# Clearing the sorted-token DRAM buffer up front instead of padding each expert's end after routing

A Trainium2 kernel in raw Bass, reviewed for correctness before it was run.

## The reference

~~~python
import numpy as np
import jax
import jax.numpy as jnp
def _softmax(x, axis=-1):
    return jax.nn.softmax(x, axis=axis)
def _gelu(x):
    return jax.nn.gelu(x, approximate=True)
def _silu(x):
    return jax.nn.silu(x)
def _sigmoid(x):
    return jax.nn.sigmoid(x)
def _layernorm(x, axis=-1, eps=1e-05):
    m = jnp.mean(x, axis=axis, keepdims=True)
    v = jnp.var(x, axis=axis, keepdims=True)
    return (x - m) / jnp.sqrt(v + eps)
def _scatter_add(tgt, idx, src, axis=0):
    return tgt.at[idx].add(src)
def _segment_sum(src, seg, n):
    return jax.ops.segment_sum(src, seg, n)
kernel_name = 'mk_decoder_postln_d1_seqx_r8_6158b8'
def setup_inputs(seed: int=0):
    np.random.seed(seed)
    _w = jnp.asarray
    def _rec_inputs():
        import jax
        import jax.numpy as jnp
        _rk = jax.random.key(seed)
        x = -0.0002928 + 1 * jax.random.normal(jax.random.fold_in(_rk, 1), (32, 64, 128), jnp.float32)
        _lenS = 64 - jax.random.randint(jax.random.fold_in(_rk, 7), (32,), 0, max(1, 64 // 4) + 1, jnp.int32)
        _lenS2 = 64 - jax.random.randint(jax.random.fold_in(_rk, 8), (32,), 0, max(1, 64 // 4) + 1, jnp.int32)
        _ctx_1024P = jax.random.normal(jax.random.fold_in(_rk, 11), (32, 16, 128), jnp.float32)
        _ctx_1024c = jax.random.dirichlet(jax.random.fold_in(_rk, 511), 0.3 * jnp.ones((16,), jnp.float32), (32, 64))
        _ctx_1024t = jnp.einsum('bsk,bkd->bsd', _ctx_1024c, _ctx_1024P)
        _ctx_1024t = _ctx_1024t * jax.lax.rsqrt(jnp.mean(jnp.square(_ctx_1024t)) + 1e-12) * 0.953939
        ctx_1024 = -1.39393e-06 + 0.999914 * (_ctx_1024t + 0.3 * jax.random.normal(jax.random.fold_in(_rk, 611), (32, 64, 128), jnp.float32))
        return (x, ctx_1024)
    x, ctx_1024 = _rec_inputs()
    def _L0_attn_setup():
        import jax, jax.numpy as jnp
        import numpy as np
        NUM_HEADS = 16
        CHUNK_SIZE = 64
        NEG_INF = -1000000000.0
        def chunk_mask(seq_len, chunk_size):
            idx = jnp.arange(seq_len)
            cid = idx // chunk_size
            future = idx[None, :] > idx[:, None]
            diff_chunk = cid[None, :] != cid[:, None]
            return future & diff_chunk
        key = jax.random.key(seed)
        k1, k2, k3 = jax.random.split(key, 3)
        S, B, E = (256, 2, 128)
        x = jax.random.normal(k1, (S, B, E), dtype=jnp.float32)
        in_proj_w = jax.random.normal(k2, (3 * E, E), dtype=jnp.float32) * E ** (-0.5)
        in_proj_b = jnp.zeros((3 * E,), dtype=jnp.float32)
        out_proj_w = jax.random.normal(k3, (E, E), dtype=jnp.float32) * E ** (-0.5)
        out_proj_b = jnp.zeros((E,), dtype=jnp.float32)
        return {'x': x, 'in_proj_w': in_proj_w, 'in_proj_b': in_proj_b, 'out_proj_w': out_proj_w, 'out_proj_b': out_proj_b}
    _L0_attn_all = _L0_attn_setup()
    _L0_attn_in = {k: v for k, v in _L0_attn_all.items() if k in ('in_proj_w', 'in_proj_b', 'out_proj_w', 'out_proj_b')}
    del _L0_attn_all
    def _L0_xattn_setup():
        import jax, jax.numpy as jnp
        import numpy as np
        N, T, HID, H = (2, 256, 128, 16)
        D = HID // H
        key = jax.random.key(seed)
        ks = jax.random.split(key, 11)
        s = 1.0 / np.sqrt(HID)
        return {'q': jax.random.normal(ks[0], (N, T, HID), jnp.float32), 'k': jax.random.normal(ks[1], (N, T, HID), jnp.float32), 'v': jax.random.normal(ks[2], (N, T, HID), jnp.float32), 'Wq': jax.random.normal(ks[3], (HID, HID), jnp.float32) * s, 'bq': jnp.zeros((HID,), jnp.float32), 'Wk': jax.random.normal(ks[4], (HID, HID), jnp.float32) * s, 'bk': jnp.zeros((HID,), jnp.float32), 'Wv': jax.random.normal(ks[5], (HID, HID), jnp.float32) * s, 'bv': jnp.zeros((HID,), jnp.float32), 'Wo': jax.random.normal(ks[6], (HID, HID), jnp.float32) * s, 'bo': jnp.zeros((HID,), jnp.float32)}
    _L0_xattn_all = _L0_xattn_setup()
    _L0_xattn_in = {k: v for k, v in _L0_xattn_all.items() if k in ('Wq', 'bq', 'Wk', 'bk', 'Wv', 'bv', 'Wo', 'bo')}
    del _L0_xattn_all
    def _L0_ffn_setup():
        import jax, jax.numpy as jnp
        import numpy as np
        D_MODEL = 128
        D_FF = 512
        NUM_M = 2
        E_ROUTER = 8 * NUM_M - 1
        D_FF_R = D_FF // NUM_M
        TOP_K = NUM_M * 2 - 1
        B, T = (2, 256)
        def _expert_stack(x, W1, b1, W2, b2):
            h = jax.nn.gelu(jnp.einsum('btd,edf->ebtf', x, W1) + b1[:, None, None, :], approximate=False)
            return jnp.einsum('ebtf,efd->ebtd', h, W2) + b2[:, None, None, :]
        key = jax.random.key(seed)
        ks = jax.random.split(key, 12)
        s = lambda fan_in: 1.0 / np.sqrt(fan_in)
        x = jax.random.normal(ks[0], (B, T, D_MODEL), dtype=jnp.float32)
        sW1 = jax.random.uniform(ks[1], (1, D_MODEL, D_FF), jnp.float32, -s(D_MODEL), s(D_MODEL))
        sb1 = jax.random.uniform(ks[2], (1, D_FF), jnp.float32, -s(D_MODEL), s(D_MODEL))
        sW2 = jax.random.uniform(ks[3], (1, D_FF, D_MODEL), jnp.float32, -s(D_FF), s(D_FF))
        sb2 = jax.random.uniform(ks[4], (1, D_MODEL), jnp.float32, -s(D_FF), s(D_FF))
        rW1 = jax.random.uniform(ks[5], (E_ROUTER, D_MODEL, D_FF_R), jnp.float32, -s(D_MODEL), s(D_MODEL))
        rb1 = jax.random.uniform(ks[6], (E_ROUTER, D_FF_R), jnp.float32, -s(D_MODEL), s(D_MODEL))
        rW2 = jax.random.uniform(ks[7], (E_ROUTER, D_FF_R, D_MODEL), jnp.float32, -s(D_FF_R), s(D_FF_R))
        rb2 = jax.random.uniform(ks[8], (E_ROUTER, D_MODEL), jnp.float32, -s(D_FF_R), s(D_FF_R))
        gW = jax.random.uniform(ks[9], (D_MODEL, E_ROUTER), jnp.float32, -s(D_MODEL), s(D_MODEL))
        gb = jax.random.uniform(ks[10], (E_ROUTER,), jnp.float32, -s(D_MODEL), s(D_MODEL))
        return {'x': x, 'sW1': sW1, 'sb1': sb1, 'sW2': sW2, 'sb2': sb2, 'rW1': rW1, 'rb1': rb1, 'rW2': rW2, 'rb2': rb2, 'gW': gW, 'gb': gb}
    _L0_ffn_all = _L0_ffn_setup()
    _L0_ffn_in = {k: v for k, v in _L0_ffn_all.items() if k in ('sW1', 'sb1', 'sW2', 'sb2', 'rW1', 'rb1', 'rW2', 'rb2', 'gW', 'gb')}
    del _L0_ffn_all
    return {'x': x, 'ctx_1024': ctx_1024, 'L0_attn_in_proj_w': _L0_attn_in['in_proj_w'], 'L0_attn_in_proj_b': _L0_attn_in['in_proj_b'], 'L0_attn_out_proj_w': _L0_attn_in['out_proj_w'], 'L0_attn_out_proj_b': _L0_attn_in['out_proj_b'], 'L0_xattn_Wq': _L0_xattn_in['Wq'], 'L0_xattn_bq': _L0_xattn_in['bq'], 'L0_xattn_Wk': _L0_xattn_in['Wk'], 'L0_xattn_bk': _L0_xattn_in['bk'], 'L0_xattn_Wv': _L0_xattn_in['Wv'], 'L0_xattn_bv': _L0_xattn_in['bv'], 'L0_xattn_Wo': _L0_xattn_in['Wo'], 'L0_xattn_bo': _L0_xattn_in['bo'], 'L0_ffn_sW1': _L0_ffn_in['sW1'], 'L0_ffn_sb1': _L0_ffn_in['sb1'], 'L0_ffn_sW2': _L0_ffn_in['sW2'], 'L0_ffn_sb2': _L0_ffn_in['sb2'], 'L0_ffn_rW1': _L0_ffn_in['rW1'], 'L0_ffn_rb1': _L0_ffn_in['rb1'], 'L0_ffn_rW2': _L0_ffn_in['rW2'], 'L0_ffn_rb2': _L0_ffn_in['rb2'], 'L0_ffn_gW': _L0_ffn_in['gW'], 'L0_ffn_gb': _L0_ffn_in['gb']}
def reference(x, ctx_1024, L0_attn_in_proj_w, L0_attn_in_proj_b, L0_attn_out_proj_w, L0_attn_out_proj_b, L0_xattn_Wq, L0_xattn_bq, L0_xattn_Wk, L0_xattn_bk, L0_xattn_Wv, L0_xattn_bv, L0_xattn_Wo, L0_xattn_bo, L0_ffn_sW1, L0_ffn_sb1, L0_ffn_sW2, L0_ffn_sb2, L0_ffn_rW1, L0_ffn_rb1, L0_ffn_rW2, L0_ffn_rb2, L0_ffn_gW, L0_ffn_gb):
    import jax
    import jax.numpy as jnp
    def _L0_attn_ref(x, in_proj_w, in_proj_b, out_proj_w, out_proj_b):
        import jax, jax.numpy as jnp
        import numpy as np
        NUM_HEADS = 16
        CHUNK_SIZE = 64
        NEG_INF = -1000000000.0
        def chunk_mask(seq_len, chunk_size):
            idx = jnp.arange(seq_len)
            cid = idx // chunk_size
            future = idx[None, :] > idx[:, None]
            diff_chunk = cid[None, :] != cid[:, None]
            return future & diff_chunk
        S, B, E = x.shape
        H = NUM_HEADS
        D = E // H
        qkv = x @ in_proj_w.T + in_proj_b
        q, k, v = jnp.split(qkv, 3, axis=-1)
        q = q.reshape(S, B, H, D)
        k = k.reshape(S, B, H, D)
        v = v.reshape(S, B, H, D)
        scale = 1.0 / jnp.sqrt(jnp.asarray(D, dtype=x.dtype))
        scores = jnp.einsum('sbhd,tbhd->bhst', q * scale, k)
        mask = chunk_mask(S, CHUNK_SIZE)
        scores = jnp.where(mask[None, None, :, :], NEG_INF, scores)
        attn = jax.nn.softmax(scores, axis=-1)
        out = jnp.einsum('bhst,tbhd->sbhd', attn, v).reshape(S, B, E)
        return out @ out_proj_w.T + out_proj_b
    def _L0_xattn_ref(q, k, v, Wq, bq, Wk, bk, Wv, bv, Wo, bo):
        import jax, jax.numpy as jnp
        import numpy as np
        N, T, HID, H = (2, 256, 128, 16)
        D = HID // H
        n, t, _ = q.shape
        qh = (q @ Wq + bq).reshape(n, H, t, D)
        kh = (k @ Wk + bk).reshape(n, H, t, D)
        vh = (v @ Wv + bv).reshape(n, H, t, D)
        scores = jnp.einsum('nhtd,nhsd->nhts', qh, kh) / jnp.sqrt(jnp.float32(HID))
        attn = jax.nn.softmax(scores, axis=1)
        out = jnp.einsum('nhts,nhsd->nhtd', attn, vh).reshape(n, t, H * D)
        return out @ Wo + bo
    def _L0_ffn_ref(x, sW1, sb1, sW2, sb2, rW1, rb1, rW2, rb2, gW, gb):
        import jax, jax.numpy as jnp
        import numpy as np
        D_MODEL = 128
        D_FF = 512
        NUM_M = 2
        E_ROUTER = 8 * NUM_M - 1
        D_FF_R = D_FF // NUM_M
        TOP_K = NUM_M * 2 - 1
        B, T = (2, 256)
        def _expert_stack(x, W1, b1, W2, b2):
            h = jax.nn.gelu(jnp.einsum('btd,edf->ebtf', x, W1) + b1[:, None, None, :], approximate=False)
            return jnp.einsum('ebtf,efd->ebtd', h, W2) + b2[:, None, None, :]
        shared_enc = _expert_stack(x, sW1, sb1, sW2, sb2).sum(0)
        weights = jax.nn.softmax(x @ gW + gb, axis=-1)
        topv, topi = jax.lax.top_k(weights, TOP_K)
        gated = (jax.nn.one_hot(topi, E_ROUTER, dtype=weights.dtype) * topv[..., None]).sum(axis=-2)
        router_out = _expert_stack(x, rW1, rb1, rW2, rb2)
        router_enc = jnp.einsum('ebtd,bte->btd', router_out, gated)
        return shared_enc + router_enc + x
    x = _layernorm(x + _L0_attn_ref(x, L0_attn_in_proj_w, L0_attn_in_proj_b, L0_attn_out_proj_w, L0_attn_out_proj_b), axis=-1)
    x = _layernorm(x + _L0_xattn_ref(x, ctx_1024, ctx_1024, L0_xattn_Wq, L0_xattn_bq, L0_xattn_Wk, L0_xattn_bk, L0_xattn_Wv, L0_xattn_bv, L0_xattn_Wo, L0_xattn_bo), axis=-1)
    x = _layernorm(x + _L0_ffn_ref(x, L0_ffn_sW1, L0_ffn_sb1, L0_ffn_sW2, L0_ffn_sb2, L0_ffn_rW1, L0_ffn_rb1, L0_ffn_rW2, L0_ffn_rb2, L0_ffn_gW, L0_ffn_gb), axis=-1)
    return x
_drawn_inputs = setup_inputs
def setup_inputs(seed=0):
    import zlib
    import numpy as np
    out = dict(_drawn_inputs(seed))
    spreads = {'L0_attn_in_proj_b': (0.0, 0.1),
     'L0_attn_out_proj_b': (0.0, 0.1),
     'L0_xattn_bq': (0.0, 0.712),
     'L0_xattn_bk': (0.0, 0.605),
     'L0_xattn_bv': (0.0, 0.1),
     'L0_xattn_bo': (0.0, 0.1)}
    factors = {'L0_ffn_sb1': 6.415,
     'L0_ffn_sb2': 4.365,
     'L0_ffn_rW1': 2.716,
     'L0_ffn_rb1': 8.0,
     'L0_ffn_rb2': 8.0,
     'L0_ffn_gW': 2.772,
     'L0_ffn_gb': 8.0}
    for name, (base, spread) in spreads.items():
        noise = np.random.default_rng([zlib.crc32(name.encode()), seed]).standard_normal(out[name].shape)
        drawn = base * np.exp(spread * noise) if base else spread * noise
        out[name] = jnp.asarray(drawn.astype(out[name].dtype))
    for name, factor in factors.items():
        out[name] = (out[name] * factor).astype(out[name].dtype)
    return out
~~~

## The kernel before

This version passed the check below.

Parts that the change does not touch are left out, as marked.

~~~python
from contextlib import ExitStack
import concourse.bass as bass
from concourse import mybir
F32 = mybir.dt.float32
I32 = mybir.dt.int32
BF16 = mybir.dt.bfloat16
ALU = mybir.AluOpType
ACT = mybir.ActivationFunctionType
AX_X = mybir.AxisListType.X
P = 128
E = 128
S, B = 32, 64
T = S * B
NG = T // P
NC = 4
D = 8
NP = NG
OCT = 4
PAIRS = 4
EPS = 1e-5
W_Q, W_K, W_V, W_O, X_Q, X_K, X_V, X_O = (i * E for i in range(8))
C_ID = 0
C_HG = 128
C_H4 = 132
C_N2 = 136
C_PAR = 138
C_TRI = 140
C_POS = C_TRI + P
C_BIAS = C_POS + 1
C_END = C_BIAS + 3
R_BO, R_XQ, R_XK, R_XO, R_XV = (i * E for i in range(5))
R_END = 6 * E
NE = 15
FE = 256
NX = NE + 2
TOPK = 3
EW = FE + 2 * E + 2
ROOM = T + P
NT = (TOPK * T + NE * (P - 1)) // P
TABLE = NT + -NT % 4
NL = NC + 2
RUNS = NL * NE
DONE_BY = tuple((4 * P * TOPK * (c + 1) + NE * (P - 1)) // P for c in range(NC))
SOON = (NC - 1) * 4 * TOPK
NB = 8
NS = 5
XW = E + 2
ROWS = NE * ROOM + P
K_IOTA, K_BASE, K_T, K_TP, K_J = 0, NE, 2 * NE, 2 * NE + TABLE, 2 * NE + 2 * TABLE
K_L = K_J + T // P
K_FIRST = K_L + NE * NE
K_RUN = K_FIRST + NE
K_END = K_RUN + RUNS + 1
def build(nc, x_t, x_n, ctx_k, ctx_v, w_pack, c_pack, b_row, e_w, e_b2, g_w, g_b, k_row, dst_rows, out):
    v_scr = nc.dram_tensor("v_scr", [T, E], F32).ap()
    x1_scr = nc.dram_tensor("x1_scr", [T, E], F32).ap()
    x_srt = nc.dram_tensor("x_srt", [ROWS, XW], F32).ap()
    y_tok = nc.dram_tensor("y_tok", [NT * P + TOPK * T, E], F32).ap()
    with ExitStack() as ctx:
        def sb(name, shape, dt=F32):
            return ctx.enter_context(nc.sbuf_tensor(name, shape, dt))
        def sem(name):
            return ctx.enter_context(nc.semaphore(name))
        psum = ctx.enter_context(nc.psum_tensor("psum", [P, 8 * 512], F32))
# ... lines 65 to 96 left out
        rstd2 = sb("rstd2", [P, 2, 4])
        nmean2 = sb("nmean2", [P, 2, 4])
        expert_w = sb("expert_w", [P, NX, EW])
        router_w = sb("router_w", [P, NE])
        router_b = sb("router_b", [P, NE])
        row_consts = sb("row_consts", [P, K_END])
        result_rows = sb("result_rows", [P, NG * TOPK + TABLE], I32)
        tri = sb("tri", [P, P], BF16)
        ones = sb("ones", [P, P], BF16)
        pad = sb("pad", [P, XW])
        route_in = sb("route_in", [P, 4, NE + 8])
        route_exp = sb("route_exp", [P, 4, NE + TOPK])
        chosen = sb("chosen", [P, NG, NE], BF16)
        chosen_sum = sb("chosen_sum", [P, NE])
        carry = sb("carry", [P, NC + 1, NE], BF16)
        y_rows = sb("y_rows", [P, TABLE], I32)
        slot = sb("slot", [P, NG * TOPK], mybir.dt.uint32)
        ends = sb("ends", [P, NE], I32)
        totals = sb("totals", [P, NL, NE])
        more_sum = sb("more_sum", [P, NL + 1, NE])
        run_end = sb("run_end", [P, NL, NE])
        run_over = sb("run_over", [P, RUNS + 2])
        run_data = sb("run_data", [P, 2, RUNS + 1])
        tile_data = sb("tile_data", [P, 32])
        t_data = sb("t_data", [P, 32], I32)
        used_f = sb("used_f", [1, TABLE])
        done_count = sb("done_count", [1, 2])
        t_late = sb("t_late", [1, NB], I32)
        t_landed = sb("t_landed", [1, 2, NB], I32)
        logit_sum = sb("logit_sum", [P, NG])
        top_experts = sb("top_experts", [P, 4, 8], mybir.dt.uint32)
# ... lines 128 to 136 left out
        rstd3 = probs[:, 2, NG * 8:NG * 9]
        nmean3 = probs[:, 2, NG * 9:NG * 10]
        var_eps3 = probs[:, 2, NG * 10:NG * 11]
        newton3 = probs[:, 2, NG * 11:NG * 12]
        selected = probs[:, 0, 0:4 * TOPK * NE].rearrange("p (a b) -> p a b", b=NE)
        one_hot = probs[:, 0, 256:256 + 4 * TOPK * NE].rearrange("p (g k e) -> p g k e", g=4, k=TOPK)
        gates = probs[:, 1, 0:NG * (NE + 1)].rearrange("p (g e) -> p g e", g=NG)
        ctx_room = expert_w[:, 0:6, 0:512]
        ctx_row, kT, v_turned = ctx_room[:, 0:2, :], ctx_room[:, 2:4, :], ctx_room[:, 4:6, :]
        x1T_room = xT
        x1T_out = x1T_room.rearrange("p (o l c t n) -> p c n l t o", o=OCT, l=4, c=NC, t=16, n=2)
        q_heads2 = q_heads_room.rearrange("p (a b h) -> p a b h", a=2, h=4)
        probs2 = k_heads_room[:, 0:3072].rearrange("p (a b) -> p a b", a=3)
        o_rowsT = k_heads_room[:, 3072:4096].rearrange("p (a b) -> p a b", a=2)
        out_cols = turned_room[:, :].rearrange("p (a b) -> p a b", a=2)
        out_rows = v_rows[:, :, :].rearrange("p g e -> p (g e)").rearrange("p (a b) -> p a b", a=2)
        o = NG * TOPK * XW
        q_row = v_blocks_room[:, o:o + 512]
        qT = v_blocks_room[:, o + 512:o + 1536].rearrange("p (a b) -> p a b", a=2)
        payloads = v_blocks_room[:, 0:NG * TOPK * XW].rearrange("p (g k e) -> p g k e", g=NG, k=TOPK)
        x2 = payloads[:, :, 0, 0:E]
        acc = x_rows
# ... lines 159 to 169 left out
        stage = ctx_kv_room[:, 0:NS * EW].rearrange("p (a b) -> p a b", a=NS)
        x_tile = k_heads_room[:, 0:NB * XW].rearrange("p (a b) -> p a b", a=NB)
        o = NB * XW
        x_tileT = k_heads_room[:, o:o + 2 * P].rearrange("p (a b) -> p a b", a=2)
        o += 2 * P
# ... lines 175 to 222 left out
        s_b2 = sem("s_b2")
        s_router_ready = sem("s_router_ready")
        s_x2_turned = sem("s_x2_turned")
        s_x2T = sem("s_x2T")
        s_logits = sem("s_logits")
        s_logits_shifted = sem("s_logits_shifted")
        s_logit_exps = sem("s_logit_exps")
        s_routed = sem("s_routed")
        s_chosen = sem("s_chosen")
        s_ranks = sem("s_ranks")
        s_slots = sem("s_slots")
        s_selected = sem("s_selected")
        s_payload_gates = sem("s_payload_gates")
        s_payloads = sem("s_payloads")
        s_scattered = sem("s_scattered")
        s_ends = sem("s_ends")
        s_filled = sem("s_filled")
        s_late_rows = sem("s_late_rows")
        s_late = sem("s_late")
        s_tables = sem("s_tables")
        s_landed = sem("s_landed")
        s_x_tile = [sem(f"s_x_tile{k}") for k in range(NB)]
        s_tile_turned = sem("s_tile_turned")
        s_x_tileT = sem("s_x_tileT")
# ... lines 247 to 303 left out
        SP = mybir.EngineType.SP
        SCALE1 = float(D) ** -0.5
        SCALE2 = float(E) ** -0.5
        CTX_EARLY = 5
        LAST_BANK = (7, 1, 2, 3)
        NORM_V = 14
        CHAIN_BANK = (5, 4, 5, 4)
        RELOAD_LAG = 9
        RELOAD_LAST = 57
        SUMS_AT = (39, 48, 57)
        ROOTS_AT = 52
        SHARED_TILES = (8, 14, 20, 26)
        SHARED_BANK = (6, 6, 5, 4)
# ... lines 317 to 331 left out
        def _(sp):
# ... lines 333 to 374 left out
            for c in range(2):
                sp.wait_ge(s_x1_stored[c], 16 * NC // 2)
            for c in range(NC):
                for h in range(2):
                    sp.dma_start(x1[:, 4 * c + h:4 * c + 4:2, :],
                                 x1_scr.rearrange("(h q x) e -> h q x e", h=2, q=P)[h][:, 2 * c:2 * c + 2, :]
                                 ).then_inc(s_x1_loaded[c], 16)
            sp.wait_ge(s_k_heads2, OCT)
            sp.wait_ge(s_v_pairs, OCT)
            sp.dma_start(expert_w[:, :, :], e_w.rearrange("x p f -> p x f")).then_inc(s_expert_w, 16)
            sp.wait_ge(s_out_psum, NP)
            sp.dma_start(b2_blocks, e_b2.rearrange("p (h a) -> p h a", h=2)).then_inc(s_b2, 16)
            sp.wait_ge(s_router_ready, 5)
            sp.dma_start(x_srt[NE * ROOM:ROWS, :], pad[:, :]).then_inc(s_filled, 16)
            sp.wait_ge(s_ends, 1)
            for e in range(0, NE, 4):
                k = min(4, NE - e)
                ends_of = nc.values_load_multi_w_load_instructions(
                    ends[0:1, e:e + k], engines=[SP], min_val=0, max_val=NE * ROOM - P,
                    skip_runtime_bounds_check_because="an expert has room for every token")[1]
                for j in range(k):
                    sp.dma_start(x_srt[bass.ds(ends_of[j], P), :], pad[:, :]).then_inc(s_filled, 16)
            def landed_by(n, least):
                return [sp.value_load(t_landed[0:1, n, k:k + 1], min_val=16 * (least // NB), max_val=16 * (TABLE // NB))
                        for k in range(NB)]
            late_rows = 16 * (1 + TOPK * NG - SOON)
            sp.wait_ge(s_late, 1)
            rows_of = [sp.value_load(t_late[0:1, k:k + 1], min_val=16, max_val=late_rows) for k in range(NB)]
            sp.wait_ge(s_tables, 1)
            sp.wait_ge(s_filled, 16 * (NE + 1))
            sp.wait_ge(s_scattered, 16 * (SOON - 1))
            for t in range(NT):
                if t % 4 == 0:
                    row_of = nc.values_load_multi_w_load_instructions(
                        tile_of(t, 0), engines=[SP], min_val=0, max_val=NE * ROOM,
                        skip_runtime_bounds_check_because="the table ends at the last tile's row")[1]
                if t < NB:
                    sp.wait_ge(s_late_rows, rows_of[t])
                else:
# ... lines 414 to 416 left out
                    sp.wait_ge(s_y_rows, (t - NB) // 4 + 1)
                sp.dma_start(x_tile[:, t % NB, :], x_srt[bass.ds(row_of[t % 4], P), :]).then_inc(s_x_tile[t % NB], 16)
                if t == NB - 1:
                    sp.wait_ge(s_landed, 1)
# ... lines 421 to 449 left out
        def _(pe):
# ... lines 451 to 666 left out
            def shared_in(k):
# ... lines 668 to 674 left out
                for a in range(2):
                    pe.matmul(shared_bank(k, a), expert_w[:, NE + h, P * a:P * a + P], x2T[:, 512 * c:512 * c + 512],
                              start=True, stop=True).then_inc(s_shared_psum, 1)
            def shared_out(c, j):
                if j == 0:
                    pe.wait_ge(s_h_shared, 4 * c + 4)
                    pe.wait_ge(s_gatesT, c // 2 + 1)
                    if c == 0:
                        pe.wait_ge(s_b2, 16)
                    if c == 1:
                        pe.wait_ge(s_acc, 1)
                    if c == 2:
                        pe.wait_ge(s_selected, NC - 1)
                    if c == NC - 1:
                        pe.wait_ge(s_ends, 2)
                    pe.matmul(bank[SHARED_BANK[c]][:, :], gatesT[:, c // 2, :], b2_blocks[:, c % 2, :], start=True, stop=False,
                              skip_group_check=True)
                o = bank[SHARED_BANK[c]][:, E * j:E * j + E]
                for k in range(2 * c, 2 * c + 2):
                    for a in range(2):
                        mm = pe.matmul(o, h_shared[c % 2][:, k % 2, a, P * j:P * j + P],
                                       expert_w[:, NE + k % 2, FE + E * a:FE + E * a + E], start=False,
                                       stop=(k % 2 == 1 and a == 1), skip_group_check=True)
                if j == 3:
# ... lines 699 to 896 left out
            def tile_out(t):
                pe.wait_ge(s_h_tile, t + 1)
                if t >= 2:
                    pe.wait_ge(s_y_tile, t - 1)
                for a in range(2):
                    mm = pe.matmul(bank[6 + t % 2][:, 0:E], h_tile[:, t % 2, a, :],
                                   tile_weights(t)[:, FE + E * a:FE + E * a + E], start=(a == 0), stop=(a == 1))
                mm.then_inc(s_tile_out, 1)
            pe.wait_ge(s_h_shared, 4 * NC)
            pe.wait_ge(s_ends, 2)
            pe.wait_ge(s_slots, NC)
            for i in range(NT + 2):
                if i < NT:
                    tile_turned(i)
                if 1 <= i < NT + 1:
                    tile_in(i - 1)
                if i == 2:
                    pe.wait_ge(s_acc, 2)
                    pe.wait_ge(s_gatesT, 2)
# ... lines 916 to 920 left out
        def _(act):
            act.dma_start(consts[:, :], c_pack).then_inc(s_const, 16)
            def q_masked(c):
                act.wait_ge(s_q_proj, c + 1)
                if c >= 2:
                    act.wait_ge(s_scores, 4 * (c - 1))
                first = 4 if c == 0 else 0
                for h in range(4):
                    a = act.activation(q_heads[:, c % 2, first:16, 32 * h:32 * h + 32],
                                       bank[0][:, :].rearrange("p (b s) -> p b s", s=S)[:, first:16, :], ACT.Identity,
                                       bias=bias_q_masked[:, h:h + 1], scale=m_hg[:, h:h + 1])
                a.then_inc(s_q_heads, 1)
# ... lines 933 to 938 left out
                a.then_inc(s_q_start, 1)
            def k_masked(c):
                act.wait_ge(s_k_proj, c + 1)
                if c >= 2:
                    act.wait_ge(s_scores, 4 * (c - 1))
                for h in range(4):
                    a = act.activation(k_heads[:, c % 2, h, :], bank[1][:, :], ACT.Identity, bias=bias_k_masked[:, h:h + 1],
                                       scale=m_h4[:, h:h + 1])
                a.then_inc(s_k_heads, 1)
            def exps(g):
                act.wait_ge(s_shifted, g + 1)
                if g >= 3:
                    act.wait_ge(s_probs_turned, g - 2)
                act.activation(probs[:, g % 3, :], bank[2 + g % 2][:, :], ACT.Exp, scale=SCALE1).then_inc(s_exps, 1)
            def u_out(g):
                act.wait_ge(s_head_psum, g + 1)
                if g >= 2:
                    act.wait_ge(s_attn_proj, g - 1)
                act.activation(head_out[:, g % 2, :], bank[4 + g % 2][:, 0:P], ACT.Identity,
# ... lines 958 to 1047 left out
            def shared_gelu(k):
                for a in range(2):
# ... lines 1050 to 1054 left out
                    act.activation(h_shared[k // 2 % 2][:, k % 2, a, :], shared_bank(k, a), ACT.Gelu,
                                   bias=expert_w[:, NE + k % 2, EW - 2 + a:EW - 1 + a]).then_inc(s_h_shared, 1)
            q_masked_start()
            q_masked(0)
# ... lines 1059 to 1079 left out
            u_out(3)
            v_apart(0)
            exps(8)
            q_masked(3)
            u_out(4)
            u_out(5)
            exps(9)
            exps(10)
            k_masked(3)
            exps(11)
            u_out(6)
            u_out(7)
            exps(12)
            u_out(8)
            v_apart(1)
            exps(13)
            u_out(9)
            x1T_by_octet(0)
            u_out(10)
            exps(14)
            u_out(11)
            exps(15)
            u_out(12)
            x1T_by_octet(1)
            u_out(13)
            u_out(14)
            u_out(15)
            x1T_by_octet(2)
            x1T_by_octet(3)
            k_masked2(2)
            q_masked_first(slice(0, 2))
            q_masked_first(slice(2, 8))
            v_apart(2)
            exps2(0)
            exps2(1)
            q_masked2(1, range(0, 2))
            q_masked2(1, range(2, 4))
            exps2(2)
            exps2(3)
            u2_out(0)
# ... lines 1120 to 1181 left out
            shared_gelu(7)
            def applied3(first, count, half):
                act.wait_ge(s_nmean3, half)
                for g in range(first, first + count):
# ... lines 1186 to 1216 left out
        def _(dve):
            dve.memset(ones[:, :], 1.0).then_inc(s_ones, 1)
            dve.memset(v_blocks[:, 0:B // 4, :].rearrange("p b e -> p (b e)"), 0.0).then_inc(s_v_zero, 1)
            dve.wait_ge(s_const, 16)
            dve.tensor_tensor(bias_q_masked[:, :], m_hg, bias_cols[:, 0:1].broadcast_to([P, 4]), ALU.mult)
            dve.tensor_tensor(bias_k_masked[:, :], m_h4, bias_cols[:, 1:2].broadcast_to([P, 4]), ALU.mult).then_inc(s_prep, 1)
            dve.memset(mean_var2[:, :, :, 2:3], EPS)
            dve.memset(more_sum[:, 0, :], 0.0)
            dve.memset(totals[:, 1, :], 1.0)
            dve.memset(run_over[:, 0:1], 1.0)
            dve.memset(run_over[:, RUNS + 1:RUNS + 2], 0.0)
            dve.memset(run_data[:, 0, RUNS:RUNS + 1], float(NE * ROOM))
            dve.memset(tile_data[:, :], 0.0)
            dve.memset(pad[:, :], 0.0).then_inc(s_router_ready, 1)
            dve.tensor_copy(tri[:, :], consts[:, C_TRI:C_TRI + P]).then_inc(s_router_ready, 1)
            def k_masked_first():
                dve.wait_ge(s_prep, 2)
                dve.wait_ge(s_first_proj, 2)
                for h in range(4):
                    ins = dve.tensor_scalar(k_heads[:, 0, h, 0:P], bank[5][:, 0:P], m_h4[:, h:h + 1], bias_k_masked[:, h:h + 1],
                                            ALU.mult, ALU.add)
                ins.then_inc(s_k_start, 1)
                dve.wait_ge(s_k_proj, 1)
# ... lines 1240 to 1243 left out
            def ctx_out(i):
# ... lines 1245 to 1251 left out
                if h == 0:
                    dve.tensor_tensor(ctx_row[:, 0, :].rearrange("p (j h d) -> p j h d", j=16, h=4),
                                      bk.rearrange("p (h j d) -> p j h d", h=4, j=16),
                                      bias_rows[:, R_XK:R_XK + E].rearrange("p (j d) -> p j d", d=D).unsqueeze(2)
                                      .broadcast_to([P, 16, 4, D]), ALU.add).then_inc(s_ctx_row, 1)
                else:
                    dve.tensor_tensor(ctx_row[:, 1, :].rearrange("p (k d j) -> p k d j", k=2, d=D),
                                      bk.rearrange("p (k j d) -> p k d j", k=2, d=D),
                                      bias_rows[:, R_XV:R_XV + 2 * E].rearrange("p (j d) -> p d j", d=D).unsqueeze(1)
                                      .broadcast_to([P, 2, D, 32]), ALU.add).then_inc(s_ctx_row, 1)
            def ctx_turned(i):
                o, h = i // 2, i % 2
# ... lines 1264 to 1313 left out
            def q_out(o):
# ... lines 1315 to 1317 left out
                dve.tensor_tensor(q_row.rearrange("p (j h d) -> p j h d", j=16, h=4),
                                  bank[4].rearrange("p (h j d) -> p j h d", h=4, j=16),
                                  bias_rows[:, R_XQ:R_XQ + E].rearrange("p (j d) -> p j d", d=D).unsqueeze(2)
                                  .broadcast_to([P, 16, 4, D]), ALU.add).then_inc(s_q_row, 1)
            def q_turned(o):
                dve.wait_ge(s_q_row, o + 1)
# ... lines 1324 to 1363 left out
            def normalise2_v(p):
                dve.wait_ge(s_inv_sums2, 2 * (p + 1))
                dve.tensor_tensor(probs2[:, p % 3, :].rearrange("p (t h) -> p t h", t=B),
                                  probs2[:, p % 3, :].rearrange("p (t h) -> p t h", t=B),
                                  inv_sums2[:, p % 2, :].unsqueeze(2).broadcast_to([P, B, 16]), ALU.mult).then_inc(s_probs2_v, 1)
            def ln2_stats(c):
                dve.wait_ge(s_cross_proj, c + 1)
# ... lines 1371 to 1394 left out
            def route_top(c):
# ... lines 1396 to 1399 left out
                dve.tensor_tensor(route_in[:, :, 0:NE], bank[CHAIN_BANK[c]][:, 0:64].rearrange("p (g e) -> p g e", e=16)[:, :, 0:NE],
                                  router_b[:, :].unsqueeze(1).broadcast_to([P, 4, NE]), ALU.add).then_inc(s_logits_shifted, 1)
                dve.wait_ge(s_logits_shifted, 2 * c + 1)
                for g in range(4):
# ... lines 1404 to 1408 left out
                o4 = one_hot[:, :, :, :]
                routed(dve.tensor_tensor(o4, row_consts[:, K_IOTA:K_IOTA + NE].unsqueeze(1).unsqueeze(1).broadcast_to([P, 4, TOPK, NE]),
                                         top_experts[:, :, 0:TOPK].unsqueeze(3).broadcast_to([P, 4, TOPK, NE]), ALU.is_equal))
                with nc.allow_low_precision(reason="zeros and ones"):
                    routed(dve.tensor_reduce(chosen[:, 4 * c:4 * c + 4, :], o4.rearrange("p g k e -> p g e k"), AX_X, ALU.add))
                with nc.allow_low_precision(reason="small whole numbers"):
                    routed(dve.tensor_reduce(chosen_sum[:, :], chosen[:, 4 * c:4 * c + 4, :].rearrange("p g e -> p e g"), AX_X, ALU.add))
                    dve.tensor_tensor(carry[:, c + 1, :], carry[:, c, :], chosen_sum[:, :], ALU.add).then_inc(s_chosen, 1)
                dve.tensor_tensor(route_exp[:, :, :], route_in[:, :, 0:NE + TOPK],
                                  route_in[:, :, NE:NE + 1].broadcast_to([P, 4, NE + TOPK]), ALU.subtract).then_inc(s_logits_shifted, 1)
            def route_slots(c):
                dve.wait_ge(s_ranks, c + 1)
                dve.tensor_tensor(selected[:, :, :].rearrange("p (g k) e -> p g k e", k=TOPK), one_hot[:, :, :, :],
                                  bank[CHAIN_BANK[c]][:, 0:64].rearrange("p (g e) -> p g e", e=16)[:, :, 0:NE]
                                  .unsqueeze(2).broadcast_to([P, 4, TOPK, NE]), ALU.mult).then_inc(s_selected, 1)
                dve.wait_ge(s_selected, c + 1)
                with nc.allow_low_precision(reason="whole numbers below 2**24"):
                    dve.tensor_reduce(slot[:, 12 * c:12 * c + 12], selected[:, :, :], AX_X, ALU.add).then_inc(s_slots, 1)
            def route_gates(c):
# ... lines 1428 to 1431 left out
                routed(dve.reciprocal(lsc, lsc))
                dve.tensor_tensor(gate, route_exp[:, :, NE:NE + TOPK], lsc.unsqueeze(2).broadcast_to([P, 4, TOPK]),
                                  ALU.mult).then_inc(s_payload_gates, 1)
                routed(dve.tensor_tensor(route_in[:, :, 0:NE], route_exp[:, :, 0:NE], lsc.unsqueeze(2).broadcast_to([P, 4, NE]), ALU.mult))
                dve.tensor_tensor(gates[:, 4 * c:4 * c + 4, 0:NE], route_in[:, :, 0:NE], chosen[:, 4 * c:4 * c + 4, :],
                                  ALU.mult).then_inc(s_gates, 1)
            def router_ready():
                dve.memset(gates[:, :, NE:NE + 1], 1.0).then_inc(s_router_ready, 1)
                dve.wait_ge(s_small, 64)
                dve.tensor_copy(run_data[:, 1, :], row_consts[:, K_RUN:K_END])
                dve.tensor_scalar(carry[:, 0, :], row_consts[:, K_BASE:K_BASE + NE], 1.0 / P, None, ALU.mult).then_inc(s_router_ready, 1)
                dve.wait_ge(s_head_psum, NG)
                dve.tensor_copy(payloads[:, :, :, E + 1].bitcast(I32),
                                result_rows[:, 0:NG * TOPK].rearrange("p (g k) -> p g k", k=TOPK)).then_inc(s_router_ready, 1)
                dve.wait_ge(s_router_ready, 5)
            def shared_result(c):
                dve.wait_ge(s_shared_out, c + 1)
                dve.scalar_tensor_tensor(out=acc[:, 4 * c:4 * c + 4, :],
                                         in0=x2[:, 4 * c:4 * c + 4, :], scalar=2.0,
                                         in1=bank[SHARED_BANK[c]].rearrange("p (g e) -> p g e", e=E),
                                         op0=ALU.mult, op1=ALU.add).then_inc(s_acc, 1)
            k_masked_first()
            row_max(0)
            row_max(1)
# ... lines 1456 to 1591 left out
            route_top(2)
            ln2_mean(3)
            route_gates(2)
            route_slots(2)
            route_top(3)
            route_gates(3)
            route_slots(3)
            count_bank = bank[CHAIN_BANK[3]]
            so_far = count_bank[:, 64:64 + NC * NE].rearrange("p (c e) -> p c e", c=NC)
            dve.tensor_copy(ends[:, :], so_far[:, NC - 1, :]).then_inc(s_ends, 1)
            dve.tensor_tensor(totals[:, 0, :], so_far[:, NC - 2, :], row_consts[:, K_FIRST:K_FIRST + NE], ALU.is_ge)
            dve.tensor_tensor(totals[:, 2:NL, :], so_far, row_consts[:, K_BASE:K_BASE + NE].unsqueeze(1).broadcast_to([P, NC, NE]),
                              ALU.subtract).then_inc(s_ends, 1)
            shared_result(0)
            dve.wait_ge(s_ends, 2)
            NJ = T // P - 1
            by_level = table_room[:, 0:NC * NE * NJ].rearrange("p (r j) -> p r j", j=NJ)
            by_expert = table_room.rearrange("p (c e j) -> p c e j", c=NL, j=NE)
            flat = totals[:, 2:NL, :].rearrange("p c e -> p (c e)")
            routed(dve.tensor_tensor(by_level, flat.unsqueeze(2).broadcast_to([P, NC * NE, NJ]),
                                     row_consts[:, K_J + 1:K_J + 1 + NJ].unsqueeze(1).broadcast_to([P, NC * NE, NJ]), ALU.is_gt))
            routed(dve.tensor_reduce(flat, by_level, AX_X, ALU.add))
            routed(dve.tensor_scalar(flat, flat, 1.0, None, ALU.add))
            for c in range(NL):
                ins = dve.tensor_tensor(by_expert[:, c, :, :], totals[:, c, :].unsqueeze(1).broadcast_to([P, NE, NE]),
                                        row_consts[:, K_L:K_FIRST].rearrange("p (e j) -> p e j", j=NE), ALU.mult)
            routed(ins)
# ... lines 1619 to 1623 left out
            routed(dve.tensor_tensor(run_end[:, :, :], run_end[:, :, :],
                                     more_sum[:, 0:NL, NE - 1:NE].broadcast_to([P, NL, NE]), ALU.add))
            dve.tensor_scalar(run_over[:, 1:RUNS + 1], run_end[:, :, :].rearrange("p c e -> p (c e)"), place, None, ALU.is_le)
            routed(dve.tensor_tensor(totals[:, :, :], totals[:, :, :], run_end[:, :, :], ALU.subtract))
            routed(dve.scalar_tensor_tensor(out=run_data[:, 0, 0:RUNS].rearrange("p (c e) -> p c e", c=NL), in0=totals[:, :, :],
                                            scalar=float(P), in1=row_consts[:, K_BASE:K_BASE + NE].unsqueeze(1)
                                            .broadcast_to([P, NL, NE]), op0=ALU.mult, op1=ALU.add))
            routed(dve.tensor_tensor(run_over[:, 0:RUNS + 1], run_over[:, 0:RUNS + 1], run_over[:, 1:RUNS + 2], ALU.subtract))
            routed(dve.tensor_tensor(run_data[:, :, :], run_data[:, :, :],
                                     run_over[:, 0:RUNS + 1].unsqueeze(1).broadcast_to([P, 2, RUNS + 1]), ALU.mult))
            routed(dve.tensor_reduce(tile_data[:, 0:2], run_data[:, :, :], AX_X, ALU.add))
            routed(dve.scalar_tensor_tensor(out=tile_data[:, 0:1], in0=place, scalar=float(P), in1=tile_data[:, 0:1],
                                            op0=ALU.mult, op1=ALU.add))
            routed(dve.tensor_scalar(tile_data[:, 0:1], tile_data[:, 0:1], float(NE * ROOM), None, ALU.min))
            routed(dve.transpose(run_data[0:64, 0, 0:32], tile_data[0:64, :]))
            dve.tensor_copy(t_data[0:64, :], run_data[0:64, 0, 0:32]).then_inc(s_tables, 1)
            dve.wait_ge(s_tables, 1)
            def expert_staged(t, expert_of):
                if t % 4 == 0:
                    expert_of = nc.values_load_multi_w_load_instructions(
                        tile_of(t, 1), engines=[mybir.EngineType.DVE], min_val=0, max_val=NE,
                        skip_runtime_bounds_check_because="the table counts the experts that end before the tile")[1]
                if t >= NS:
                    dve.wait_ge(s_tile_out, t - NS + 1)
                dve.tensor_copy(stage[:, t % NS, :],
                                expert_w[:, bass.ds(expert_of[t % 4], 1), :].rearrange("p a b -> p (a b)")).then_inc(s_staged, 1)
                return expert_of
            def tile_rows(first):
                n = min(4, NT - first)
                for t in range(first, first + n):
                    dve.wait_ge(s_x_tile[t % NB], 16 * (t // NB + 1))
                dve.tensor_tensor(y_rows[:, first:first + n], x_tile[:, first % NB:first % NB + n, E + 1].bitcast(I32),
                                  result_rows[:, NG * TOPK + first:NG * TOPK + first + n], ALU.max).then_inc(s_y_rows, 1)
            def xinT_out(t):
                dve.wait_ge(s_tile_turned, t + 1)
# ... lines 1659 to 1710 left out
            def sum_mean(c0, c1):
                gs = slice(4 * c0, 4 * c1)
                dve.scalar_tensor_tensor(out=nmean3[:, gs], in0=mean_var3[:, gs, 0], scalar=-1.0,
                                         in1=rstd3[:, gs], op0=ALU.mult, op1=ALU.mult).then_inc(s_nmean3, 1)
            def sum_applied(first, count, root):
                dve.wait_ge(s_nmean3, root)
                for g in range(first, first + count):
# ... lines 1718 to 1755 left out
            sum_stats(NC - 1)
            dve.wait_ge(s_rstd3, 1)
            root_newton(NC - 1, NC)
            sum_mean(NC - 1, NC)
            sum_applied(4 * (NC - 1), 2, 3)
        @block.gpsimd
        def _(pool):
            pool.memset(v_blocks[:, B // 4:B, :].rearrange("p b e -> p (b e)"), 0.0).then_inc(s_v_zero, 1)
            pool.memset(minus_half[:, :], -0.5)
            def x_biased(c):
                if c == 0:
                    pool.wait_ge(s_x_rows, 16)
                    pool.wait_ge(s_bias_rows, 16)
                pool.tensor_tensor(x_rows[:, 4 * c:4 * c + 4, :], x_rows[:, 4 * c:4 * c + 4, :],
                                   bias_rows[:, R_BO:R_BO + E].unsqueeze(1).broadcast_to([P, 4, E]), ALU.add).then_inc(s_x_biased, 1)
            def normalise(g):
                pool.wait_ge(s_inv_sums, 2 * (g + 1))
                pool.tensor_tensor(probs[:, g % 3, :].rearrange("p (a t) -> p a t", t=S),
                                   probs[:, g % 3, :].rearrange("p (a t) -> p a t", t=S),
                                   inv_sums[:, g % 2, :].unsqueeze(2).broadcast_to([P, 16, S]), ALU.mult).then_inc(s_probs, 1)
            def rsqrt1(c):
                pool.wait_ge(s_ln1, 3 * (c + 1))
                pool.tensor_scalar(rstd1[:, c % 2, :], mean_var1[:, c % 2, :, 1], EPS, None, ALU.add).then_inc(s_rstd1, 1)
                pool.wait_ge(s_rstd1, 2 * (c + 1) - 1)
                pool.tensor_tensor(rstd1[:, c % 2, :], rstd1[:, c % 2, :], minus_half[:, :], ALU.pow).then_inc(s_rstd1, 1)
            def normalise2(p):
                pool.wait_ge(s_inv_sums2, 2 * (p + 1))
                pool.tensor_tensor(probs2[:, p % 3, :].rearrange("p (t h) -> p t h", t=B),
                                   probs2[:, p % 3, :].rearrange("p (t h) -> p t h", t=B),
                                   inv_sums2[:, p % 2, :].unsqueeze(2).broadcast_to([P, B, 16]), ALU.mult).then_inc(s_probs2, 1)
            def x1_biased(c):
                pool.wait_ge(s_x1_loaded[c], 32)
                pool.tensor_tensor(x1[:, 4 * c:4 * c + 4, :], x1[:, 4 * c:4 * c + 4, :],
                                   bias_rows[:, R_XO:R_XO + E].unsqueeze(1).broadcast_to([P, 4, E]), ALU.add).then_inc(s_x1_biased, 1)
            def rsqrt2(c):
                pool.wait_ge(s_ln2, 4 * (c + 1))
                pool.tensor_tensor(rstd2[:, c % 2, :], rstd2[:, c % 2, :], minus_half[:, :], ALU.pow).then_inc(s_rstd2, 1)
            def scatter(first, count):
                for n in range(first, first + count):
                    g, k = n // TOPK, n % TOPK
                    if n % 12 == 0:
                        pool.wait_ge(s_slots, g // 4 + 1)
                        pool.wait_ge(s_payload_gates, g // 4 + 1)
                        pool.wait_ge(s_payloads, 2 * (g // 4) + 2)
                    if n == SOON:
                        pool.wait_ge(s_late_rows, 16)
                    pool.indirect_dma_start(out=x_srt, out_offset=bass.IndirectOffsetOnAxis(
                        ap=slot[:, n:n + 1], axis=0), in_=payloads[:, g, k, :], in_offset=None).then_inc(s_scattered if 1 <= n < SOON else s_late_rows, 16)
            normalise(0)
            normalise(1)
# ... lines 1806 to 1857 left out
            for t in range(NT):
                pool.wait_ge(s_y_tile, t + 1)
                pool.wait_ge(s_y_rows, t // 4 + 1)
                pool.indirect_dma_start(out=y_tok, out_offset=bass.IndirectOffsetOnAxis(
                    ap=y_rows[:, t:t + 1].bitcast(mybir.dt.uint32), axis=0),
                    in_=y_tile[:, t % NB, :], in_offset=None).then_inc(s_y_scattered[t % NB], 16)
            pool.wait_ge(s_scattered, 16 * (SOON - 1))
            pool.wait_ge(s_late_rows, 16 * (1 + TOPK * NG - SOON))
            for k in range(NB):
                pool.wait_ge(s_y_scattered[k], 16 * len(range(k, NT, NB)))
def layout(inputs):
    import numpy as np
# ... lines 1870 to 1907 left out
    a["k_row"] = np.concatenate([e, ROOM * e, t, P * t, P * np.arange(T // P),
                                 (e[None, :] <= e[:, None]).ravel(), ROOM * e + P, np.tile(e, NL), [NE]]).astype(np.float32)
# ... lines 1910 to 1912 left out
def kernel(**inputs):
# ... lines 1914 to 1918 left out
    args = [nc.dram_tensor(n, a.shape, mybir.dt.from_np(a.dtype), kind="ExternalInput").ap()
            for n, a in arrays.items()]
    out = nc.dram_tensor("out", (S, B, E), F32, kind="ExternalOutput").ap()
# ... lines 1922 to 1925 left out
~~~

## The change

The rows of `x_srt` that no token reaches must read as zero when a tile is loaded. The earlier version wrote a zero block after each expert's last row, which needed the final counts in SBUF and fifteen register-addressed DMAs on the critical path. This version zeroes all of `x_srt` during the attention phases, with eight large DMAs on the Activation queue that read a small zeroed piece of `expert_w` before the expert weights are loaded there. The scatter and the weight load wait for the fills, and `pad`, `ends` and their semaphore steps go away.

~~~diff
--- before.py
+++ after.py
@@ -45,8 +45,10 @@
 NB = 8
 NS = 5
 XW = E + 2
 ROWS = NE * ROOM + P
+Z = 2 * XW
+FILLS = 8
 K_IOTA, K_BASE, K_T, K_TP, K_J = 0, NE, 2 * NE, 2 * NE + TABLE, 2 * NE + 2 * TABLE
 K_L = K_J + T // P
 K_FIRST = K_L + NE * NE
 K_RUN = K_FIRST + NE
@@ -102,17 +104,15 @@
         row_consts = sb("row_consts", [P, K_END])
         result_rows = sb("result_rows", [P, NG * TOPK + TABLE], I32)
         tri = sb("tri", [P, P], BF16)
         ones = sb("ones", [P, P], BF16)
-        pad = sb("pad", [P, XW])
         route_in = sb("route_in", [P, 4, NE + 8])
         route_exp = sb("route_exp", [P, 4, NE + TOPK])
         chosen = sb("chosen", [P, NG, NE], BF16)
         chosen_sum = sb("chosen_sum", [P, NE])
         carry = sb("carry", [P, NC + 1, NE], BF16)
         y_rows = sb("y_rows", [P, TABLE], I32)
         slot = sb("slot", [P, NG * TOPK], mybir.dt.uint32)
-        ends = sb("ends", [P, NE], I32)
         totals = sb("totals", [P, NL, NE])
         more_sum = sb("more_sum", [P, NL + 1, NE])
         run_end = sb("run_end", [P, NL, NE])
         run_over = sb("run_over", [P, RUNS + 2])
@@ -142,8 +142,9 @@
         one_hot = probs[:, 0, 256:256 + 4 * TOPK * NE].rearrange("p (g k e) -> p g k e", g=4, k=TOPK)
         gates = probs[:, 1, 0:NG * (NE + 1)].rearrange("p (g e) -> p g e", g=NG)
         ctx_room = expert_w[:, 0:6, 0:512]
         ctx_row, kT, v_turned = ctx_room[:, 0:2, :], ctx_room[:, 2:4, :], ctx_room[:, 4:6, :]
+        zeros = expert_w[:, NX - 1, 0:Z]
         x1T_room = xT
         x1T_out = x1T_room.rearrange("p (o l c t n) -> p c n l t o", o=OCT, l=4, c=NC, t=16, n=2)
         q_heads2 = q_heads_room.rearrange("p (a b h) -> p a b h", a=2, h=4)
         probs2 = k_heads_room[:, 0:3072].rearrange("p (a b) -> p a b", a=3)
@@ -233,8 +234,9 @@
         s_slots = sem("s_slots")
         s_selected = sem("s_selected")
         s_payload_gates = sem("s_payload_gates")
         s_payloads = sem("s_payloads")
+        s_zeros = sem("s_zeros")
         s_scattered = sem("s_scattered")
         s_ends = sem("s_ends")
         s_filled = sem("s_filled")
         s_late_rows = sem("s_late_rows")
@@ -380,29 +382,19 @@
                                  x1_scr.rearrange("(h q x) e -> h q x e", h=2, q=P)[h][:, 2 * c:2 * c + 2, :]
                                  ).then_inc(s_x1_loaded[c], 16)
             sp.wait_ge(s_k_heads2, OCT)
             sp.wait_ge(s_v_pairs, OCT)
+            sp.wait_ge(s_filled, 16 * FILLS)
             sp.dma_start(expert_w[:, :, :], e_w.rearrange("x p f -> p x f")).then_inc(s_expert_w, 16)
             sp.wait_ge(s_out_psum, NP)
             sp.dma_start(b2_blocks, e_b2.rearrange("p (h a) -> p h a", h=2)).then_inc(s_b2, 16)
-            sp.wait_ge(s_router_ready, 5)
-            sp.dma_start(x_srt[NE * ROOM:ROWS, :], pad[:, :]).then_inc(s_filled, 16)
-            sp.wait_ge(s_ends, 1)
-            for e in range(0, NE, 4):
-                k = min(4, NE - e)
-                ends_of = nc.values_load_multi_w_load_instructions(
-                    ends[0:1, e:e + k], engines=[SP], min_val=0, max_val=NE * ROOM - P,
-                    skip_runtime_bounds_check_because="an expert has room for every token")[1]
-                for j in range(k):
-                    sp.dma_start(x_srt[bass.ds(ends_of[j], P), :], pad[:, :]).then_inc(s_filled, 16)
             def landed_by(n, least):
                 return [sp.value_load(t_landed[0:1, n, k:k + 1], min_val=16 * (least // NB), max_val=16 * (TABLE // NB))
                         for k in range(NB)]
             late_rows = 16 * (1 + TOPK * NG - SOON)
             sp.wait_ge(s_late, 1)
             rows_of = [sp.value_load(t_late[0:1, k:k + 1], min_val=16, max_val=late_rows) for k in range(NB)]
             sp.wait_ge(s_tables, 1)
-            sp.wait_ge(s_filled, 16 * (NE + 1))
             sp.wait_ge(s_scattered, 16 * (SOON - 1))
             for t in range(NT):
                 if t % 4 == 0:
                     row_of = nc.values_load_multi_w_load_instructions(
@@ -685,9 +677,9 @@
                         pe.wait_ge(s_acc, 1)
                     if c == 2:
                         pe.wait_ge(s_selected, NC - 1)
                     if c == NC - 1:
-                        pe.wait_ge(s_ends, 2)
+                        pe.wait_ge(s_ends, 1)
                     pe.matmul(bank[SHARED_BANK[c]][:, :], gatesT[:, c // 2, :], b2_blocks[:, c % 2, :], start=True, stop=False,
                               skip_group_check=True)
                 o = bank[SHARED_BANK[c]][:, E * j:E * j + E]
                 for k in range(2 * c, 2 * c + 2):
@@ -902,9 +894,9 @@
                     mm = pe.matmul(bank[6 + t % 2][:, 0:E], h_tile[:, t % 2, a, :],
                                    tile_weights(t)[:, FE + E * a:FE + E * a + E], start=(a == 0), stop=(a == 1))
                 mm.then_inc(s_tile_out, 1)
             pe.wait_ge(s_h_shared, 4 * NC)
-            pe.wait_ge(s_ends, 2)
+            pe.wait_ge(s_ends, 1)
             pe.wait_ge(s_slots, NC)
             for i in range(NT + 2):
                 if i < NT:
                     tile_turned(i)
@@ -944,8 +936,15 @@
                 for h in range(4):
                     a = act.activation(k_heads[:, c % 2, h, :], bank[1][:, :], ACT.Identity, bias=bias_k_masked[:, h:h + 1],
                                        scale=m_h4[:, h:h + 1])
                 a.then_inc(s_k_heads, 1)
+            def rows_cleared(first, count):
+                act.wait_ge(s_zeros, 1)
+                for i in range(first, first + count):
+                    n = ROWS * XW // P // Z
+                    part = x_srt.rearrange("(p r q) e -> p r (q e)", p=P, q=2)
+                    part = part[:, i * n // FILLS:(i + 1) * n // FILLS, :]
+                    act.dma_start(part, zeros.unsqueeze(1).broadcast_to([P, part.shape[1], Z])).then_inc(s_filled, 16)
             def exps(g):
                 act.wait_ge(s_shifted, g + 1)
                 if g >= 3:
                     act.wait_ge(s_probs_turned, g - 2)
@@ -1085,8 +1084,9 @@
             u_out(5)
             exps(9)
             exps(10)
             k_masked(3)
+            rows_cleared(0, 4)
             exps(11)
             u_out(6)
             u_out(7)
             exps(12)
@@ -1106,8 +1106,9 @@
             u_out(15)
             x1T_by_octet(2)
             x1T_by_octet(3)
             k_masked2(2)
+            rows_cleared(4, 4)
             q_masked_first(slice(0, 2))
             q_masked_first(slice(2, 8))
             v_apart(2)
             exps2(0)
@@ -1226,9 +1227,8 @@
             dve.memset(run_over[:, 0:1], 1.0)
             dve.memset(run_over[:, RUNS + 1:RUNS + 2], 0.0)
             dve.memset(run_data[:, 0, RUNS:RUNS + 1], float(NE * ROOM))
             dve.memset(tile_data[:, :], 0.0)
-            dve.memset(pad[:, :], 0.0).then_inc(s_router_ready, 1)
             dve.tensor_copy(tri[:, :], consts[:, C_TRI:C_TRI + P]).then_inc(s_router_ready, 1)
             def k_masked_first():
                 dve.wait_ge(s_prep, 2)
                 dve.wait_ge(s_first_proj, 2)
@@ -1442,9 +1442,9 @@
                 dve.tensor_scalar(carry[:, 0, :], row_consts[:, K_BASE:K_BASE + NE], 1.0 / P, None, ALU.mult).then_inc(s_router_ready, 1)
                 dve.wait_ge(s_head_psum, NG)
                 dve.tensor_copy(payloads[:, :, :, E + 1].bitcast(I32),
                                 result_rows[:, 0:NG * TOPK].rearrange("p (g k) -> p g k", k=TOPK)).then_inc(s_router_ready, 1)
-                dve.wait_ge(s_router_ready, 5)
+                dve.wait_ge(s_router_ready, 4)
             def shared_result(c):
                 dve.wait_ge(s_shared_out, c + 1)
                 dve.scalar_tensor_tensor(out=acc[:, 4 * c:4 * c + 4, :],
                                          in0=x2[:, 4 * c:4 * c + 4, :], scalar=2.0,
@@ -1597,14 +1597,13 @@
             route_gates(3)
             route_slots(3)
             count_bank = bank[CHAIN_BANK[3]]
             so_far = count_bank[:, 64:64 + NC * NE].rearrange("p (c e) -> p c e", c=NC)
-            dve.tensor_copy(ends[:, :], so_far[:, NC - 1, :]).then_inc(s_ends, 1)
             dve.tensor_tensor(totals[:, 0, :], so_far[:, NC - 2, :], row_consts[:, K_FIRST:K_FIRST + NE], ALU.is_ge)
             dve.tensor_tensor(totals[:, 2:NL, :], so_far, row_consts[:, K_BASE:K_BASE + NE].unsqueeze(1).broadcast_to([P, NC, NE]),
                               ALU.subtract).then_inc(s_ends, 1)
             shared_result(0)
-            dve.wait_ge(s_ends, 2)
+            dve.wait_ge(s_ends, 1)
             NJ = T // P - 1
             by_level = table_room[:, 0:NC * NE * NJ].rearrange("p (r j) -> p r j", j=NJ)
             by_expert = table_room.rearrange("p (c e j) -> p c e j", c=NL, j=NE)
             flat = totals[:, 2:NL, :].rearrange("p c e -> p (c e)")
@@ -1761,8 +1760,9 @@
         @block.gpsimd
         def _(pool):
             pool.memset(v_blocks[:, B // 4:B, :].rearrange("p b e -> p (b e)"), 0.0).then_inc(s_v_zero, 1)
             pool.memset(minus_half[:, :], -0.5)
+            pool.memset(zeros, 0.0).then_inc(s_zeros, 1)
             def x_biased(c):
                 if c == 0:
                     pool.wait_ge(s_x_rows, 16)
                     pool.wait_ge(s_bias_rows, 16)
@@ -1792,8 +1792,10 @@
                 pool.tensor_tensor(rstd2[:, c % 2, :], rstd2[:, c % 2, :], minus_half[:, :], ALU.pow).then_inc(s_rstd2, 1)
             def scatter(first, count):
                 for n in range(first, first + count):
                     g, k = n // TOPK, n % TOPK
+                    if n == 0:
+                        pool.wait_ge(s_filled, 16 * FILLS)
                     if n % 12 == 0:
                         pool.wait_ge(s_slots, g // 4 + 1)
                         pool.wait_ge(s_payload_gates, g // 4 + 1)
                         pool.wait_ge(s_payloads, 2 * (g // 4) + 2)
~~~

## The check

The check is the build for the chip, then a run in the instruction-level simulator with its race detector on. The run must end, and the outputs must be finite and agree with the reference within bounds. The ways it can end:

A. it passes
B. a data race: two accesses to the same memory (SBUF, PSUM or DRAM) that nothing orders, a PSUM bank conflict among them
C. a semaphore race: a wait that different increments can meet, or an increment or clear that is not ordered with a wait and can change what the wait sees
D. deadlock or hang: instructions wait on each other for ever, whether the build finds the cycle, the simulator stops, or the run times out
E. NaN or inf turns up in an output or on the way
F. wrong values: finite, but they differ from the reference by more than the check allows
G. a read of memory that was never written or still holds another tile's data, or an access out of bounds
H. the build refuses the kernel: no space, an operand or instruction that the hardware rules do not allow, or a check of the builder such as low-precision accumulation
I. the chip stops the program with an error

## The review, before the run

**Fill geometry.** `ROOM` is 2176, so `ROWS` is 15·2176+128 = 32768. `XW` is 130 and `Z` is 260. `ROWS * XW // P // Z` gives 128. The view `"(p r q) e -> p r (q e)"` with p=128, q=2 also has r=128, and each `(q e)` run is 260 contiguous elements. Eight parts of 16 cover r exactly, with no gap or overlap. Part and source are both [128, 16, 260]. The zero step is on the source side only, which a DMA may repeat. Each part is about 2048 runs of 1040 bytes, or 128 data descriptors per engine over 16 engines, far below the queue limit.

**The zero source.** `zeros = expert_w[:, NX - 1, 0:Z]` is block 16, and 260 ≤ `EW` = 514. The visible early tenant of `expert_w` is `ctx_room`, blocks 0 to 5, so they are disjoint. Pool writes it once and increments `s_zeros`. ACT waits `act.wait_ge(s_zeros, 1)` before each group of fills. The weight load overwrites the block only after `sp.wait_ge(s_filled, 16 * FILLS)`, when all eight fills have finished reading. Both the write-read and the read-write pairs are closed.

**x_srt in DRAM.** Writers are the fills and then the scatters. Scatter n=0 is preceded by `pool.wait_ge(s_filled, 16 * FILLS)`, and later scatters follow in Pool order. SP's tile loads come after SP's own wait on the fills and after the unchanged `s_scattered` and `s_late_rows` waits. Rows past an expert's end, and the spare tile at `NE * ROOM`, are zero from the fills. Column E+1 of those rows reads as integer 0, as it did with `pad`. The fills interleave by row but share no byte.

**s_filled.** 4+4 DMAs of 16 give 128. Both waits ask for exactly 128, so no partial mix of completions can satisfy them.

**s_router_ready.** Remaining increments are `tri`, the `gates` memset, `carry` and the payload column, four in all. The DVE wait is now 4 and the SP wait is gone. The untagged memsets of `more_sum`, `run_data` and `tile_data` still precede the `tri` copy on DVE, whose increment covers them as the `pad` memset's did.

**s_ends.** One increment remains, on the second `totals` instruction. The three visible waits went from 2 to 1. Both remaining reads of `so_far` are finished at that increment, so PE's reuse of bank 4 for the last shared chunk is still behind DVE's reads.

**Ordering lost on SP.** SP no longer waits on `s_ends` or `s_router_ready`. It still waits `s_tables`, which DVE raises after its own waits on both. The `x_tile` loads into `k_heads_room` therefore know no less than before; `s_out_psum` also stays in front.

**Deadlock.** The second fill group follows `k_masked2(2)` on ACT, and SP already waited for all `s_k_heads2` before this point. The fills need nothing SP issues later. Pool's wait sits at the first scatter, long after ACT has issued the fills. Delaying the weight load delays its consumers and everything SP issues after it, none of which the fills need.

**Build.** `pad` and `ends` leave SBUF and one semaphore is added. The int-indexed slice, `unsqueeze` and `broadcast_to` are forms used elsewhere on access patterns, and ACT already issues a DMA. Numerics are untouched.

**Least trust.** The renumbered waits: an omitted line still waiting for `s_router_ready` 5 or `s_ends` 2 would hang. PE and Pool can get the order of `s_router_ready` transitively through `s_chosen`, `s_slots` and `s_payload_gates`, so such a wait on it is not needed. Next is an unseen alias of block 16 of `expert_w`; the two older waits before the load match the `ctx_room` readers only, which argues against one.

Chances: A 88%, B 4%, C 1%, D 3%, E 0.5%, F 1%, G 1%, H 1%, I 0.5%.

Forecast: A.

## The result

The version passed the check. It also gave the right result on a Trainium2 chip.

## Why

No run with a part left out is shown, so the account rests on the printed lines and on the pass itself. Every "would have" below is not run.

**Coverage of `x_srt`.** `ROWS * XW // P // Z` is 32768·130/128/260 = 128, which equals the r dimension of `"(p r q) e -> p r (q e)"`. With `FILLS` at 8, each part takes 16 of the 128 steps, and no remainder is dropped. The highest tile start the loads allow is `NE * ROOM` = 32640, and 128 rows from there end at `ROWS`. Every row a tile can load has therefore been written. The slice bounds `i * n // FILLS` and `(i + 1) * n // FILLS` meet, so even a `FILLS` that did not divide 128 would drop nothing, if the calls of `rows_cleared` were changed to issue exactly its `FILLS` parts; an `n` smaller than r would have left rows as the simulator's NaN.

**Fill before scatter.** Both write `x_srt`, from different queues. `pool.wait_ge(s_filled, 16 * FILLS)` stands at `n == 0`, and later scatters follow it in Pool's program, given that the calls of `scatter`, which are left out, go in order of `n`. The eight fills share one semaphore. The Trainium skill's page on DMA bandwidth and descriptors says that partial counts do not tell which bytes have landed. Here both waits ask for the total, 4·16 + 4·16 = 128, so all eight must have finished. A wait for a smaller count could have let a late zero write land on a scattered token.

**Fill before tile load.** The removed `sp.wait_ge(s_filled, 16 * (NE + 1))` has a replacement earlier in SP's program, in front of the weight load. The tile loads come later on SP, after the unchanged `s_scattered` wait and, for the first `NB` tiles, the late-row waits; part of what later tiles wait for is left out.

**The zero source.** `zeros` is block 16 of `expert_w`, and `ctx_room` takes blocks 0 to 5. Pool's memset raises `s_zeros`, and `rows_cleared` waits for it. The weight load overwrites the block only behind SP's wait for all fills. Without that wait, a fill could have copied weights into `x_srt`.

**The `s_ends` renumbering.** The copy into `ends` is gone and one increment remains, on the second `totals` instruction, the last printed read of `so_far`. `CHAIN_BANK[3]` and `SHARED_BANK[3]` are both 4, so PE's last shared chunk reuses the bank those counts are read from. `pe.wait_ge(s_ends, 1)` keeps it behind the reads. An increment on the first `totals` instruction instead would have left that wait not covering the second read, though PE's wait for `s_acc` before its second chunk, raised by DVE after both reads, may order it as well. A wait left at 2 could never be met, since the count stops at 1.

**The `s_router_ready` renumbering.** Four increments remain: `tri`, the `gates` memset, `carry` and the payload column. DVE waits for 4. SP's wait for 5 went away with the padding that needed it.

**No cycle.** On ACT, the second `rows_cleared` precedes `exps2(0)`, so it precedes the cross-attention results on which `x2` and the routing depend. Pool's first scatter needs `s_slots`, which comes from that routing. Apart from what precedes them in ACT's program, the fills wait only for `s_zeros`, raised near the top of Pool's program. Nothing in the fills waits for a scatter or for the weight load.

**Values.** Rows without a token read as zero, as `pad` gave. Column `E + 1` is integer zero there, so the `ALU.max` in `tile_rows` still selects the entry from `result_rows`.

The evidence does not settle timing, nor which left-out lines also order these accesses. The pass shows that no left-out wait on a renumbered semaphore hung, and that the race detector found no conflict over block 16.

## On a chip

The version gave the right result on a Trainium2 chip, but a correct chip run shows only the order that occurred; the simulator's race detector looks for accesses that nothing orders, in the one run it made. What carries over is that every printed hand-over of the fills waits for the full count of 128: the Trainium skill's page on DMA bandwidth and descriptors says that only a DMA's full 16 means all its data has landed, and eight such DMAs make 128. Whether the early fills slow other DMA traffic or shorten the kernel rests on nothing shown.

## The review in hindsight

The forecast of A was right. The deciding step was to give each removed wait its replacement: "Both waits ask for exactly 128, so no partial mix of completions can satisfy them", together with the geometry that makes 8 parts of 16 cover all 128 steps. The `s_ends` step was equally useful, because it tied the remaining increment to PE's reuse of bank 4 instead of only matching numbers.

One argument is weaker than it needed to be. "Pool's wait sits at the first scatter, long after ACT has issued the fills" speaks of time, which orders nothing. The printed code gives a dependency: the second `rows_cleared` precedes `exps2(0)` on ACT, and the scatter's `s_slots` depends on the routing that follows the cross attention. The conclusion was the same.

The place named as least trusted, a left-out wait with the old count, was a fair choice, and the pass closed it.

## What to carry to other kernels

When a late fix-up is replaced by an early clear of a whole buffer, check that the clear covers every element that can be read, that its writes are ordered before the first real write as well as before the reads, and that its source is not overwritten while the clears still read it. When several DMAs in flight together, with no order among them, share one semaphore, wait only for their full total. When an increment is removed, recount every wait on that semaphore and check that the increment left still stands after the last access it has to cover.
